# A change to a kernel

A Trainium2 kernel in raw Bass. Each change is traced through the code before it is run; then its result is given, and at the end why.

## The inputs

From the reference program:

~~~python
kernel_name = 'mk_decoder_postln_d1_seqx_r2_d645f7'
~~~

The reference program's inputs, by name, type and shape:

~~~text
x: float32 [32, 100, 512]
ctx_1024: float32 [32, 722, 512]
L0_attn_Wq: float32 [512, 512]
L0_attn_Wk: float32 [512, 512]
L0_attn_Wv: float32 [512, 512]
L0_attn_Wo: float32 [512, 512]
L0_attn_bo: float32 [512]
L0_attn_w: float32 [16]
L0_attn_v: float32 [16]
L0_xattn_Wq: float32 [512, 512]
L0_xattn_bq: float32 [512]
L0_xattn_Wk: float32 [512, 512]
L0_xattn_bk: float32 [512]
L0_xattn_Wv: float32 [512, 512]
L0_xattn_bv: float32 [512]
L0_xattn_Wo: float32 [512, 512]
L0_xattn_bo: float32 [512]
L0_ffn_w_gate: int32 [1536, 512]
L0_ffn_w_up: int32 [1536, 512]
L0_ffn_w_down: int32 [512, 1536]
~~~

## The kernel

This version passes the check below. Parts that the changes do not touch are left out, as marked.

~~~python
from contextlib import ExitStack
import concourse.bass as bass
from concourse import mybir
B, T, S, D, H = 32, 100, 722, 512, 16
HD = D // H
F = 1536
P = 128
KD = D // P
KF = F // P
N = B * T
GT = 640
NG = N // GT
TT = GT // P
# ... lines 14 to 31 left out
def wait_apart(eng, sem, value, passed):
    wait(eng, sem, value)
    eng.sem_inc(passed, 1)
# ... lines 35 to 38 left out
def products(pe, out, terms, chunks, lhs, rhs):
    last = None
    for k in range(chunks):
        for n, (a, b) in enumerate(terms):
            last = pe.matmul(out, lhs(a, k), rhs(b, k),
                             start=(k == 0 and n == 0), stop=(k == chunks - 1 and n == len(terms) - 1))
# ... lines 45 to 51 left out
def split_weights(raws, targets, staging, sem_loaded, sem_high, sem_low, present=0):
# ... lines 53 to 55 left out
    def load(sp, which=every):
# ... lines 57 to 60 left out
    def high(act, which=every, chunks=range(KD)):
        for n in which:
            for k in chunks:
                wait(act, sem_loaded[n % 2], loaded(n))
                act.activation(targets[n][0][:, k, :], staging[n % 2][:, k, :], ACT.Copy).then_inc(sem_high, 1)
    def low(dve, which=every, chunks=range(KD)):
        for n in which:
            for k in chunks:
# ... lines 69 to 73 left out
def phase_qkv(nc, sem, xT, wq, wk, wv, w, v, q_d, k_d, v_d, rhat_d):
    UNITS = 2 * KD * 2 + TT
    RING = 7
    assert UNITS % RING == 0
    with ExitStack() as ctx:
        def sb(name, shape, dt=F32):
            return ctx.enter_context(nc.sbuf_tensor("A_" + name, shape, dt))
        W = [Split(sb, n, [P, KD, D]) for n in ("wq", "wk", "wv")]
        staging = [sb(f"wstage{i}", [P, KD, D]) for i in range(2)]
# ... lines 83 to 85 left out
        vo = [sb(f"v{i}", [P, TT, D]) for i in range(2)]
# ... lines 87 to 92 left out
        x_loaded, x_high, x_low = sem("A_x_loaded"), sem("A_x_high"), sem("A_x_low")
        unit_done, passed = sem("A_unit_done"), sem("A_passed")
# ... lines 95 to 112 left out
        def groups(eng, body):
            body(0, 0)
            body(1, 1)
            with eng.Fori(1, NG // 2) as i:
                for k in range(2):
                    body(2 * i + k, k)
            body(NG - 1, (NG - 1) % 2)
        def unit_out(u, par):
# ... lines 121 to 123 left out
            return vo[par][:, u - 16, :], ps[u % RING][:, 0:D]
        with nc.Block() as block:
# ... lines 126 to 129 left out
            def _(sp):
                x_cols = xT.rearrange("(k p) t -> p k t", p=P)
                def load_x(g):
                    sp.dma_start(xraw[:, :, :], x_cols[:, :, col(g * GT, GT)]).then_inc(x_loaded, 16)
                def store(g, par):
                    for n, dst in ((0, q_d), (1, k_d)):
                        wait_apart(sp, act_out, g * ACTS + 4 * (n + 1), passed)
                        wait_apart(sp, dve_out, g * DVES + 4 * (n + 1), passed)
                        sp.dma_start(dst.rearrange("(m p) t -> p m t", p=P)[:, :, col(g * GT, GT)],
                                     qk[par][n][:, :, :]).then_inc(stored[par], 16)
                    wait_apart(sp, act_out, (g + 1) * ACTS, passed)
                    wait_apart(sp, dve_out, (g + 1) * DVES, passed)
# ... lines 142 to 149 left out
                def body(g, par):
                    if not later(g):
                        return
                    sp.wait_ge(x_low, g)
                    load_x(g)
                    store(g - 1, 1 - par)
# ... lines 156 to 158 left out
                store(NG - 1, (NG - 1) % 2)
                sp.wait_ge(rhat_stored, 16)
                sp.wait_ge(stored[0], 48 * ((NG + 1) // 2))
                sp.wait_ge(stored[1], 48 * (NG // 2))
            @block.gpsimd
            def _(pool):
                def body(g, par):
                    if not later(g):
                        pool.iota(dist_i[:, :], [[-1, T]], base=0, channel_multiplier=1).then_inc(consts, 1)
                        return
                    pool.wait_ge(x_loaded, 16 * g + 16)
                    if not isinstance(g, int) or g > 1:
                        wait_apart(pool, unit_done, (g - 1) * UNITS, passed)
                    pool.tensor_copy(xs[par][0][:, :, :], xraw[:, :, :]).then_inc(x_high, 1)
                    pool.wait_ge(x_high, g)
                    pool.tensor_tensor(xs[par][1][:, :, :], xraw[:, :, :], xs[par][0][:, :, :].bitcast(F32),
                                       ALU.subtract).then_inc(x_low, 1)
# ... lines 176 to 180 left out
            def _(act):
                act.wait_ge(x_loaded, 16)
                for k in range(KD):
                    act.activation(xs[0][0][:, k, :], xraw[:, k, :], ACT.Copy).then_inc(first_high, 1)
# ... lines 185 to 192 left out
                def body(g, par):
                    if not isinstance(g, int) or g > 1:
                        act.wait_ge(stored[par], 24 * (g - par))
                    for u in range(0, UNITS, 2):
                        dst, src = unit_out(u, par)
                        act.wait_ge(unit_done, g * UNITS + u + 1)
                        act.activation(dst, src, ACT.Copy).then_inc(act_out, 1)
                        if not later(g) and u % 4 == 2 and u // 4 < QUADS:
                            table_exp(u // 4)
                groups(act, body)
            @block.vector
            def _(dve):
                dve.wait_ge(x_loaded, 16)
# ... lines 206 to 211 left out
                def table_arguments(m):
# ... lines 213 to 218 left out
                    for h in range(4 * m, 4 * m + 4):
                        dve.tensor_scalar(rhat[:, h, :], dist[:, :], neg_w[:, h:h + 1], vb[:, h:h + 1],
                                          ALU.mult, ALU.add).then_inc(arg_done, 1)
                def table_rest(m):
                    heads, done = rhat[:, 4 * m:4 * m + 4, :], 2 * m
                    dve.wait_ge(arg_exp, m + 2)
                    if m == 0:
                        dve.tensor_scalar(ev[:, :], ev[:, :], 1.0, ISQ, ALU.add, ALU.mult).then_inc(rhat_step, 1)
                    dve.tensor_scalar(heads, heads, 1.0, None, ALU.add).then_inc(arg_done, 1)
# ... lines 228 to 232 left out
                def body(g, par):
                    if not isinstance(g, int) or g > 1:
                        dve.wait_ge(stored[par], 24 * (g - par))
                    for u in range(1, UNITS, 2):
                        dst, src = unit_out(u, par)
                        dve.wait_ge(unit_done, g * UNITS + u + 1)
                        dve.tensor_copy(dst, src).then_inc(dve_out, 1)
                        if not later(g) and u // 4 < QUADS:
                            if u == 1:
                                for m in range(QUADS):
                                    table_arguments(m)
                            if u % 4 == 3:
                                table_rest(u // 4)
                groups(dve, body)
            @block.tensor
            def _(pe):
                def body(g, par):
                    pe.wait_ge(x_low, g + 1)
                    for u in range(UNITS):
                        wait_out(pe, g, u - RING)
                        if not later(g):
                            pe.wait_ge(w_low, KD * (min(u // 8, 2) + 1))
                        x = xs[par]
                        if u < 16:
                            w, m, h = u // 8, u // 2 % 4, u % 2
                            last = products(pe, ps[u % RING][:, 0:HALF], SPLIT, KD,
                                            lambda a, k: W[w][a][:, k, m * P:(m + 1) * P],
                                            lambda b, k: x[b][:, k, h * HALF:(h + 1) * HALF])
                        else:
                            i = u - 16
                            last = products(pe, ps[u % RING][:, 0:D], SPLIT, KD,
                                            lambda a, k: x[a][:, k, i * P:(i + 1) * P],
                                            lambda b, k: W[2][b][:, k, :])
                        last.then_inc(unit_done, 1)
                groups(pe, body)
def phase_self_attention(nc, sem, q_d, k_d, v_d, rhat_d, o_d, next_w, staging):
# ... lines 269 to 271 left out
    with ExitStack() as ctx:
        def sb(name, shape, dt=F32):
            return ctx.enter_context(nc.sbuf_tensor("B_" + name, shape, dt))
        def psum(name):
            return ctx.enter_context(nc.psum_tensor("B_" + name, [P, 512], F32))
        qs = [sb(f"q{i}", [P, QUADS, 2, T]) for i in range(2)]
        kd = [sb(f"kdiag{i}", [P, QUADS, 4, 2, T]) for i in range(2)]
        vs = [sb(f"v{i}", [T, 2, D]) for i in range(2)]
# ... lines 280 to 302 left out
        stored, passed = [sem("B_stored0"), sem("B_stored1")], sem("B_passed")
        def quads(eng, step):
# ... lines 305 to 307 left out
            with eng.Fori(1, PAIRS // 2) as i:
# ... lines 309 to 315 left out
        with nc.Block() as block:
            @block.sync
            def _(sp):
# ... lines 319 to 331 left out
                def load_v(p, par):
                    sp.dma_start(vs[par][:, :, :], v_d[col(p * 2 * T, 2 * T), :].rearrange("(b t) n -> t b n", b=2))\
                      .then_inc(v_loaded[par], 16)
                def store(p, par):
                    wait_apart(sp, o_done, PQ * (p + 1), passed)
# ... lines 337 to 348 left out
                with sp.Fori(0, PAIRS // 2 - 1) as i:
# ... lines 350 to 362 left out
            def _(pool):
# ... lines 364 to 373 left out
                def normalise(n, s):
                    pool.wait_ge(inv_done, n + 1)
                    pool.wait_ge(exp_done, 4 * n + 4)
                    wait(pool, t_done, n - 1)
                    pool.tensor_tensor(pn[s % 2][:, :, :], e[s % 4][:, :, :],
                                       inv[:, s % 4, :].unsqueeze(2).broadcast_to([T, 4, T]), ALU.mult)\
                        .then_inc(norm_done, 1)
                def step(p, par, n, s):
                    if started(n, 2):
                        normalise(n - 2, s - 2)
                quads(pool, step)
                for back in (2, 1):
                    normalise(QUADS * B - back, STEPS - back)
            LAG = 5
            @block.scalar
            def _(act):
# ... lines 390 to 397 left out
                def take_result(p, n, s):
# ... lines 399 to 402 left out
                    act.activation(oo[par][:, :, m, b, :], ps_o[m % 2][:, 0:2 * T].rearrange("p (a t) -> p a t", a=2),
                                   ACT.Copy).then_inc(o_done, 1)
# ... lines 405 to 449 left out
            def _(pe):
# ... lines 451 to 465 left out
                def weighted_sum(p, n, s):
# ... lines 467 to 471 left out
                    for g in range(2):
                        c = (2 * m + g) * 2 * HD
                        last = pe.matmul(ps_o[m % 2][2 * HD * g:2 * HD * (g + 1), 0:2 * T], vs[par][:, b, c:c + 2 * HD],
# ... lines 475 to 489 left out
def phase_norm_and_queries(nc, sem, o_d, x, W, bo, bq, x1_d, cq_d, raws, next_w, staging):
    QU = KD * 2
    with ExitStack() as ctx:
        def sb(name, shape, dt=F32):
            return ctx.enter_context(nc.sbuf_tensor("C_" + name, shape, dt))
        def psum(name):
            return ctx.enter_context(nc.psum_tensor("C_" + name, [P, 512], F32))
        bo_b, bq_c = sb("bo_b", [P, D]), sb("bq_c", [P, KD])
        oraw, os = sb("oraw", [P, KD, GT]), Split(sb, "o", [P, KD, GT])
        xb = sb("xb", [P, TT, D])
        r = [sb(f"r{i}", [P, D]) for i in range(2)]
# ... lines 501 to 505 left out
        x1 = sb("x1", [P, TT, D])
# ... lines 507 to 518 left out
        x_loaded, xb_done = sem("C_x_loaded"), sem("C_xb_done")
# ... lines 520 to 524 left out
        q_stored, passed = sem("C_q_stored"), sem("C_passed")
        def former(n, i):
            return n if i == 0 else n - 1
        with nc.Block() as block:
# ... lines 529 to 531 left out
            def _(sp):
# ... lines 533 to 538 left out
                def load_x(g):
                    if later(g):
                        sp.wait_ge(r_done, TT * g)
                    sp.dma_start(xb[:, :, :], x[col(g * GT, GT), :].rearrange("(i p) n -> p i n", p=P))\
                      .then_inc(x_loaded, 16)
                def store(g):
                    wait_apart(sp, x1_done, TT * (g + 1), passed)
                    sp.dma_start(x1_d[col(g * GT, GT), :].rearrange("(i p) n -> p i n", p=P), x1[:, :, :])\
                      .then_inc(x1_stored, 16)
                def store_q(g):
                    for m in range(KD):
                        for done in (ql_done, qh_done):
                            wait_apart(sp, done, QU * g + 2 * (m + 1), passed)
# ... lines 552 to 556 left out
                sp.dma_start(bo_b[:, :], bo.rearrange("(a n) -> a n", a=1).broadcast_to([P, D])).then_inc(b_loaded, 16)
# ... lines 558 to 563 left out
                def body(g, ahead_x=True, ahead_o=True):
                    store(g + 1)
                    if ahead_x:
                        load_x(g + 2)
                    if ahead_o:
                        load_o(g + 3)
                    store_q(g)
                with sp.Fori(0, NG - 3) as g:
                    body(g)
                body(NG - 3, ahead_o=False)
                body(NG - 2, ahead_x=False, ahead_o=False)
                store_q(NG - 1)
                sp.wait_ge(x1_stored, 16 * NG)
                sp.wait_ge(q_stored, 128 * NG)
            def low_o(eng, g, k):
                eng.wait_ge(o_high, KD * g + k + 1)
                eng.wait_ge(o_loaded[k], 16 * g + 16)
                if later(g):
                    eng.wait_ge(y_done, TT * g)
                eng.tensor_tensor(os[1][:, k, :], oraw[:, k, :], os[0][:, k, :].bitcast(F32),
                                  ALU.subtract).then_inc(o_low, 1)
            @block.gpsimd
            def _(pool):
                pool.memset(minus_half[:, :], -0.5).then_inc(consts, 1)
                pool.memset(ident[:, :], 0.0).then_inc(consts, 1)
                pool.wait_ge(consts, 2)
# ... lines 590 to 605 stand in the diff
                    pool.wait_ge(qf_done, n + 1)
                    if later(g) and u == 0:
                        pool.wait_ge(q_stored, 128 * g)
                    pool.tensor_tensor(qo[1][:, u // 2, u % 2 * HALF:(u % 2 + 1) * HALF], qf[u % 4][:, :],
                                       qo[0][:, u // 2, u % 2 * HALF:(u % 2 + 1) * HALF].bitcast(F32),
                                       ALU.subtract).then_inc(ql_done, 1)
                def body(g, ahead=True):
# ... lines 613 to 619 stand in the diff
                with pool.Fori(1, NG - 2) as g:
                    body(g)
                body(NG - 2, ahead=False)
                for u in range(QU):
                    low_q(NG - 1, u)
            @block.scalar
            def _(act):
                def high_o(g):
                    for k in range(KD):
# ... lines 629 to 631 left out
                        act.activation(os[0][:, k, :], oraw[:, k, :], ACT.Copy).then_inc(o_high, 1)
                def high_x1(g):
                    for i in range(TT):
# ... lines 635 to 638 left out
                        act.activation(x1s[0][:, :, i * P:(i + 1) * P],
                                       ps_t[i % 2][:, :].rearrange("p (k c) -> p k c", k=KD), ACT.Copy)\
                           .then_inc(th_done, 1)
                def high_q(g):
                    for u in range(QU):
# ... lines 644 to 646 left out
                        act.activation(qo[0][:, u // 2, u % 2 * HALF:(u % 2 + 1) * HALF], qf[u % 4][:, :], ACT.Copy)\
                           .then_inc(qh_done, 1)
                def body(g, ahead=True):
                    high_x1(g)
                    if ahead:
                        high_o(g + 2)
                    high_q(g)
# ... lines 654 to 659 left out
                with act.Fori(1, NG - 2) as g:
                    body(g)
                body(NG - 2, ahead=False)
                high_x1(NG - 1)
                high_q(NG - 1)
            @block.vector
            def _(dve):
                def normalise(n, i, s):
                    dve.wait_ge(rstd_done, n + 1)
                    dve.tensor_scalar(x1[:, i, :], r[s][:, :], mv[s][:, 0:1], rstd[s][:, 0:1],
                                      ALU.subtract, ALU.mult).then_inc(x1_done, 1)
                def norm_tile(g, i):
                    n, s = TT * g + i, i % 2
                    dve.wait_ge(y_done, n + 1)
                    dve.wait_ge(xb_done, n + 1)
                    wait(dve, x1_done, former(n, i))
                    dve.tensor_tensor(r[s][:, :], ps_y[s][:, :], xb[:, i, :], ALU.add).then_inc(r_done, 1)
                    dve.wait_ge(r_done, n + 1)
                    dve.bn_stats(stats[s][:, :], r[s][:, :]).then_inc(stat_done, 1)
                    wait_apart(dve, stat_done, n + 1, passed)
                    dve.bn_aggr(mv[s][:, :], stats[s][:, :]).then_inc(mv_done, 1)
                    dve.wait_ge(mv_done, n + 1)
                    dve.tensor_scalar(var_eps[s][:, :], mv[s][:, 1:2], EPS, None, ALU.add).then_inc(eps_done, 1)
                    if later(g) and i == 1:
                        dve.wait_ge(x1_stored, 16 * g)
                    if i:
                        normalise(n - 1, i - 1, 1 - s)
                    if i == TT - 1:
                        normalise(n, i, s)
                def low_x1(g, i):
                    n = TT * g + i
                    dve.wait_ge(t_done, n + 1)
                    dve.wait_ge(th_done, n + 1)
                    dve.tensor_tensor(x1s[1][:, :, i * P:(i + 1) * P],
# ... lines 694 to 727 stand in the diff
                    if i == 0:
                        pe.wait_ge(o_low, KD * (g + 1))
                    n = TT * g + i
                    wait(pe, r_done, former(n, i))
# ... lines 732 to 750 left out
                def body(g):
                    for i in range(TT):
                        transpose_x1(g, i)
                        project_o(g + 1, i)
                    if not later(g):
                        pe.wait_ge(w_low, 2 * KD)
                    project_q(g)
# ... lines 758 to 762 left out
                with pe.Fori(1, NG - 1) as g:
                    body(g)
                for i in range(TT):
                    transpose_x1(NG - 1, i)
                project_q(NG - 1)
def phase_cross_attention(nc, sem, ctxT, cq_d, W, bk, bv, o_d):
    ST = -(-S // P)
    LAST = S - (ST - 1) * P
    KC = (S // 2 + 1, S // 2 - 1)
    SH = S // 2
    PAIRS = H // 2
    KU = 2 * QUADS
    U = KU + ST
    assert U <= H
    with ExitStack() as ctx:
        def sb(name, shape, dt=F32):
            return ctx.enter_context(nc.sbuf_tensor("D_" + name, shape, dt))
        craw = [sb(f"craw{i}", [P, S]) for i in range(2)]
        cs = [Split(sb, f"ctx{i}", [P, KD, S]) for i in range(2)]
        ks = [sb(f"keys{i}", [P, PAIRS, S], F32R) for i in range(2)]
        vs = [sb(f"values{i}", [P, ST, D]) for i in range(2)]
        qs = sb("queries", [P, PAIRS, 2, 2, T], F32R)
        e = [sb(f"e{i}", [T, ST * P]) for i in range(4)]
        pT = [sb(f"pT{i}", [P, ST, QT]) for i in range(2)]
        oo = [sb(f"o{i}", [P, QUADS, 2 * T]) for i in range(2)]
        bk_c, bv_c = sb("bk_c", [P, KD]), sb("bv_c", [P, KD])
        neg_max, rowsum, inv = (sb(n, [T, 4]) for n in ("neg_max", "rowsum", "inv"))
        ident = sb("ident", [P, P])
        ps_s = [ctx.enter_context(nc.psum_tensor(f"D_ps_s{i}", [P, 1024], F32)) for i in range(2)]
        ps_t = [ctx.enter_context(nc.psum_tensor(f"D_ps_t{i}", [P, 512], F32)) for i in range(2)]
# ... lines 793 to 798 stand in the diff
        s_done, max_done, exp_done = sem("D_s_done"), sem("D_max_done"), sem("D_exp_done")
        inv_done, norm_done, t_done = sem("D_inv_done"), sem("D_norm_done"), sem("D_t_done")
        taken, pv_done, o_done = sem("D_taken"), sem("D_pv_done"), sem("D_o_done")
        stored, passed = [sem("D_stored0"), sem("D_stored1")], sem("D_passed")
        def both_banks(s):
            t = ps_s[s % 2][0:T, :]
            return bass.AP(t.tensor, t.offset, [list(t.ap[0]), [513, 2], [1, SH]])
        def batches(eng, step):
# ... lines 807 to 809 left out
            with eng.Fori(1, B // 2 - 1) as i:
# ... lines 811 to 817 left out
            return (u + u // 4) % 2
        def bank_of_quad(h):
            return (h + h // 4 + 1) % 2 if h < U else 1
        def unit_here(b, h):
            return h < U and not (isinstance(b, int) and b == B - 1)
# ... lines 823 to 835 stand in the diff
                            c_rows[bass.ds(b, 1), :, k, :].rearrange("a p t -> (a p) t")
                        sp.dma_start(craw[k % 2][:, :], src).then_inc(c_loaded[k % 2], 16)
                def load_q(b, half):
                    g = slice(PAIRS // 2 * half, PAIRS // 2 * (half + 1))
# ... lines 840 to 844 left out
                                             q_rows[:, j, g, a, col(b * T, T)]).then_inc(q_loaded[half], 16)
                def store(b, par):
                    wait_apart(sp, o_done, QUADS * (b + 1), passed)
                    for r in range(4):
# ... lines 849 to 858 stand in the diff
                load_ctx(1)
                def body(b, par, first, last):
                    if not first:
                        sp.wait_ge(s_done, H * b)
                        load_q(b, 1)
                    if not last:
                        load_ctx(b + 2)
                    if not first:
                        store(b - 1, 1 - par)
                    if not (isinstance(b, int) and b == B - 1):
                        sp.wait_ge(s_done, H * b + H // 2)
                        load_q(b + 1, 0)
                body(0, 0, True, False)
                body(1, 1, False, False)
                with sp.Fori(1, B // 2 - 1) as i:
# ... lines 874 to 881 left out
            def _(pool):
# ... lines 883 to 887 left out
                for i in range(4):
                    pool.memset(e[i][:, S:ST * P], 0.0).then_inc(consts, 1)
                for i in range(2):
                    pool.memset(vs[i][:, ST - 1, :], 0.0).then_inc(consts, 1)
                def split(b, par):
                    for k in range(KD):
# ... lines 894 to 900 stand in the diff
                                           cs[par][0][:, k, :].bitcast(F32), ALU.subtract).then_inc(c_low, 1)
                pool.wait_ge(c_low, KD)
                split(1, 1)
                with pool.Fori(1, B // 2) as i:
# ... lines 905 to 908 left out
            def key_cols(u):
                return (0, KC[0]) if u % 2 == 0 else (KC[0], S)
            @block.scalar
            def _(act):
                def unit(b, par, u):
# ... lines 914 to 923 left out
                    rows = P if i < ST - 1 else LAST
                    if i == 0:
                        wait(act, pv_done, QUADS * (b - 1))
                    act.activation(vs[par][0:rows, i, :], ps_p[bank(u)][0:rows, 0:D], ACT.Copy).then_inc(v_done, 1)
                def take_tiles(b, h):
                    n, quad = H * b + h, QUADS * b + h // 4
                    for half in range(2):
# ... lines 931 to 933 left out
                        act.activation(pT[h // 4 % 2][:, 3 * half:3 * half + 3, h % 4 * T:(h % 4 + 1) * T],
                                       ps_t[half][:, 0:3 * T].rearrange("p (a t) -> p a t", a=3),
                                       ACT.Copy).then_inc(taken, 1)
                def exps(n, h):
# ... lines 938 to 941 left out
                    act.activation(e[h % 4][:, 0:S].rearrange("p (a b) -> p a b", a=2), both_banks(h), ACT.Exp,
                                   bias=neg_max[:, h % 4:h % 4 + 1],
                                   accum_out=rowsum[:, h % 4:h % 4 + 1]).then_inc(exp_done, 1)
                def step(b, par, h):
                    exps(H * b + h, h)
                    if unit_here(b, h):
                        unit(b + 1, 1 - par, h)
# ... lines 949 to 956 stand in the diff
                act.wait_ge(consts, 9)
                for u in range(U):
                    unit(0, 0, u)
                batches(act, step)
# ... lines 961 to 963 left out
            def _(dve):
                def unit(b, par, u):
# ... lines 966 to 968 left out
                    for i, (pair, rows, low_rows) in enumerate(key_rows(u)):
# ... lines 970 to 973 left out
                        dve.scalar_tensor_tensor(
                            ks[par][low_rows, pair, c0:c1], ps_p[bank(u)][rows, 0:c1 - c0], bk_c[rows, u // 2:u // 2 + 1],
                            ks[par][rows, pair, c0:c1].bitcast(F32), ALU.add, ALU.subtract).then_inc(kl_done, 1)
# ... lines 977 to 981 left out
                def normalise(n, h):
                    dve.wait_ge(exp_done, n + 1)
                    wait(dve, norm_done, n - 3)
                    dve.reciprocal(inv[:, h % 4:h % 4 + 1], rowsum[:, h % 4:h % 4 + 1]).then_inc(inv_done, 1)
                    dve.wait_ge(inv_done, n + 1)
                    dve.tensor_scalar(e[h % 4][:, 0:S], e[h % 4][:, 0:S], inv[:, h % 4:h % 4 + 1], None, ALU.mult)\
                       .then_inc(norm_done, 1)
                def take_result(b, par, m, at):
# ... lines 990 to 992 left out
                    dve.tensor_scalar(oo[par][:, m, :], ps_p[bank_of_quad(at)][:, 0:2 * T], bv_c[:, m:m + 1], None, ALU.add)\
                       .then_inc(o_done, 1)
                def step(b, par, h):
# ... lines 996 to 999 left out
                    if started(n, 1):
                        normalise(n - 1, h - 1)
                    if h % 4 == 0 and started(n, 8):
                        if h > 4:
                            take_result(b, par, h // 4 - 2, h - 1)
                        else:
# ... lines 1006 to 1013 stand in the diff
                dve.wait_ge(b_loaded, 32)
                dve.wait_ge(consts, 9)
                for u in range(U):
                    unit(0, 0, u)
                batches(dve, step)
                normalise(H * B - 1, H - 1)
# ... lines 1020 to 1022 left out
            def _(pe):
                def unit_read(b, u):
                    if 0 <= u < KU:
                        pe.wait_ge(kl_done, 2 * (KU * b + u + 1))
                    else:
                        wait(pe, v_done, ST * b + max(u - KU + 1, 0))
                def unit(b, par, u):
# ... lines 1030 to 1034 left out
                    c = cs[par]
# ... lines 1036 to 1040 left out
                    else:
                        i = u - KU
                        rows = P if i < ST - 1 else LAST
                        last = products(pe, ps_p[bank(u)][0:rows, 0:D], SPLIT, KD,
# ... lines 1045 to 1047 left out
                def scores(b, par, n, h):
# ... lines 1049 to 1054 left out
                    for half, (c0, c1) in enumerate(((0, KC[0]), (S - KC[0], S))):
# ... lines 1056 to 1069 left out
                def weighted_sum(b, par, m, at):
                    quad = QUADS * b + m
                    pe.wait_ge(taken, 8 * quad + 8)
                    if m == 0:
                        pe.wait_ge(v_done, ST * (b + 1))
                    out = ps_p[bank_of_quad(at)]
                    for i in range(ST):
                        for g in range(2):
                            c = (2 * m + g) * 2 * HD
                            last = pe.matmul(out[2 * HD * g:2 * HD * (g + 1), 0:2 * T], vs[par][:, i, c:c + 2 * HD],
                                             pT[m % 2][:, i, 2 * T * g:2 * T * (g + 1)],
                                             start=(i == 0), stop=(i == ST - 1), tile_position=(0, 2 * HD * g))
                    last.then_inc(pv_done, 1)
                def step(b, par, h):
# ... lines 1084 to 1087 left out
                    if h % 4 == 3 and started(n, 7):
                        if isinstance(b, int) and b == B - 1:
                            pe.wait_ge(v_done, ST * B)
# ... lines 1091 to 1107 left out
def phase_feed_forward(nc, sem, o_d, x1_d, wo, bo, w_gate, w_up, w_down, out):
    PIECES = 3 * KD
    SLOTS = 4
    with ExitStack() as ctx:
        def sb(name, shape, dt=F32):
            return ctx.enter_context(nc.sbuf_tensor("E_" + name, shape, dt))
        def psum(name):
            return ctx.enter_context(nc.psum_tensor("E_" + name, [P, 512], F32))
# ... lines 1116 to 1121 left out
        wos = Split(sb, "wo", [P, KD, D])
        acts = Split(sb, "acts", [P, KD, GT])
        oraw = sb("oraw", [P, KD, GT])
        x2 = sb("x2", [P, TT, D])
        x1b = [sb(f"x1b{i}", [P, D]) for i in range(2)]
        bo_b = sb("bo_b", [P, D])
        gated = [sb(f"gated{i}", [P, HALF]) for i in range(2)]
        r = {n: sb("r_" + n, [P, D]) for n in "ab"}
# ... lines 1130 to 1133 left out
        y = [sb(f"y{i}", [P, D]) for i in range(2)]
# ... lines 1135 to 1159 left out
        stored, passed = [sem("E_stored0"), sem("E_stored1")], sem("E_passed")
# ... lines 1161 to 1163 left out
        def groups(eng, body):
            body(0)
            with eng.Fori(1, NG - 1) as g:
# ... lines 1167 to 1174 left out
        def place(t, n):
            return t[:, n, :] if n < 2 * KD else t[:, n, :].rearrange("p (a n) -> p a n", n=D)
        with nc.Block() as block:
            @block.sync
            def _(sp):
# ... lines 1180 to 1198 left out
                sp.dma_start(x2[:, 0:KD, :], wo.rearrange("(k p) n -> p k n", p=P)).then_inc(wo_loaded, 16)
                sp.dma_start(bo_b[:, :], bo.rearrange("(a n) -> a n", a=1).broadcast_to([P, D])).then_inc(b_loaded, 16)
# ... lines 1201 to 1203 left out
                for n in range(PIECES):
# ... lines 1205 to 1207 left out
                    sp.dma_start(slot.rearrange("p (a n) -> p a n", n=D) if n >= 2 * KD else slot, piece(n))\
# ... lines 1209 to 1212 left out
                with sp.If(sp.value_load(inexact[0:1, 0:1], min_val=0, max_val=1) == 1):
                    for n in range(PIECES):
                        sp.wait_ge(int_done, PIECES + n)
                        sp.dma_start(w_int[:, 0, :].rearrange("p (a n) -> p a n", n=D) if n >= 2 * KD else
                                     w_int[:, 0, :], piece(n)).then_inc(again_loaded, 16)
                load_o(1)
                def body(g, ahead=True):
                    for i in range(TT):
                        load_x1(g + 1, i)
                        if i == 0 and ahead:
                            load_o(g + 2)
                        store(g, i)
                body(0)
                with sp.Fori(1, NG - 2) as g:
                    body(g)
                body(NG - 2, ahead=False)
                for i in range(TT):
                    store(NG - 1, i)
                sp.wait_ge(stored[0], 16 * ((TT + 1) // 2) * NG)
                sp.wait_ge(stored[1], 16 * (TT // 2) * NG)
            @block.gpsimd
            def _(pool):
# ... lines 1235 to 1240 left out
                def add_bias(g, i):
                    pool.wait_ge(x1_loaded[i % 2], 16 * slot_count(g, i) + 16)
                    pool.tensor_tensor(x1b[i % 2][:, :], x1b[i % 2][:, :], bo_b[:, :], ALU.add).then_inc(x1b_done, 1)
# ... lines 1244 to 1256 left out
                def body(g):
                    low_h(g)
                    for i in range(TT):
                        add_bias(g + 1, i)
                        rstd_of("b", TT * g + i)
                        rstd_of("a", TT * (g + 1) + i)
                for i in range(TT):
                    add_bias(0, i)
# ... lines 1265 to 1269 left out
                low_h(NG - 1)
                for i in range(TT):
                    rstd_of("b", TT * (NG - 1) + i)
            @block.scalar
            def _(act):
                def high_o(g):
# ... lines 1276 to 1278 left out
                    for k in range(KD):
                        act.activation(acts[0][:, k, :], oraw[:, k, :], ACT.Copy).then_inc(o_high, 1)
                def high_x2(g, i):
                    act.wait_ge(t_done, TT * g + i + 1)
                    act.activation(acts[0][:, :, i * P:(i + 1) * P],
                                   ps_t[i % 2][:, :].rearrange("p (k c) -> p k c", k=KD), ACT.Copy)\
                       .then_inc(th_done, 1)
                def silu_and_high(g):
                    def high(u):
                        c, h = unit(u)
                        act.wait_ge(h_done, HU * g + u + 1)
                        act.activation(hs[0][:, c, h * HALF:(h + 1) * HALF], gated[u % 2][:, :], ACT.Copy)\
                           .then_inc(hh_done, 1)
                    for u in range(HU):
# ... lines 1293 to 1297 left out
                        if u == 0:
                            high_x2(g, TT - 1)
# ... lines 1300 to 1303 left out
                act.activation(wos[0][:, :, :], x2[:, 0:KD, :], ACT.Copy).then_inc(wo_high, 1)
                high_o(0)
                def convert(n, source, tile, ready):
                    act.wait_ge(*ready)
                    act.activation(place(tile, n), source.rearrange("p (a n) -> p a n", n=D) if n >= 2 * KD else source,
                                   ACT.Copy).then_inc(int_done, 1)
# ... lines 1310 to 1316 stand in the diff
                    for n in range(PIECES):
                        convert(n, w_int[:, 0, :], w_f32, (again_loaded, 16 * n + 16))
                    act.wait_ge(int_done, 2 * PIECES)
                act.sem_inc(w_ready, 1)
                def body(g):
                    silu_and_high(g)
                    high_o(g + 1)
                    for i in range(TT - 1):
                        high_x2(g + 1, i)
                groups(act, body)
                silu_and_high(NG - 1)
            @block.vector
            def _(dve):
                def add_and_stats(name, n, add):
                    wait(dve, norm_done[name], n)
                    add(r[name][:, :]).then_inc(sum_done[name], 1)
                    dve.wait_ge(sum_done[name], n + 1)
                    dve.bn_stats(stats[name][:, :], r[name][:, :]).then_inc(stat_done[name], 1)
                    wait_apart(dve, stat_done[name], n + 1, passed)
                    dve.bn_aggr(mv[name][:, :], stats[name][:, :]).then_inc(mv_done[name], 1)
                    dve.wait_ge(mv_done[name], n + 1)
                    dve.tensor_scalar(var_eps[name][:, :], mv[name][:, 1:2], EPS, None, ALU.add)\
                       .then_inc(eps_done[name], 1)
                def normalise(name, n, dst):
                    dve.wait_ge(rstd_done[name], n + 1)
                    dve.tensor_scalar(dst, r[name][:, :], mv[name][:, 0:1], rstd[name][:, 0:1],
                                      ALU.subtract, ALU.mult).then_inc(norm_done[name], 1)
                def second_sum(g, i):
# ... lines 1345 to 1347 left out
                    add_and_stats("a", n, lambda dst: dve.tensor_tensor(dst, ps_y[:, :], x1b[i % 2][:, :], ALU.add))
                def third_sum(g, i):
                    n = TT * g + i
                    dve.wait_ge(d_done, n + 1)
                    add_and_stats("b", n, lambda dst: dve.scalar_tensor_tensor(
                        dst, ps_d[:, :], FSCALE, x2[:, i, :], ALU.mult, ALU.add))
                def third_norm(g, i):
                    wait(dve, stored[i % 2], 16 * slot_count(g, i))
                    normalise("b", TT * g + i, y[i % 2][:, :])
                def low_o(g):
                    for k in range(KD):
                        dve.wait_ge(o_high, KD * g + k + 1)
                        dve.wait_ge(o_loaded, 16 * g + 16)
                        dve.tensor_tensor(acts[1][:, k, :], oraw[:, k, :], acts[0][:, k, :].bitcast(F32),
                                          ALU.subtract).then_inc(o_low, 1)
                def low_x2(g, i):
                    n = TT * g + i
                    dve.wait_ge(t_done, n + 1)
                    dve.wait_ge(th_done, n + 1)
                    dve.tensor_tensor(acts[1][:, :, i * P:(i + 1) * P],
                                      ps_t[i % 2][:, :].rearrange("p (k c) -> p k c", k=KD),
                                      acts[0][:, :, i * P:(i + 1) * P].bitcast(F32), ALU.subtract)\
                       .then_inc(tl_done, 1)
                def gate(g):
                    for u in range(HU):
# ... lines 1373 to 1377 left out
                        if u == 0:
                            low_x2(g, TT - 1)
                def body(g):
                    gate(g)
                    low_o(g + 1)
                    for i in range(TT):
                        third_sum(g, i)
                        second_sum(g + 1, i)
                        third_norm(g, i)
                        normalise("a", TT * (g + 1) + i, x2[:, i, :])
                        if i:
                            low_x2(g + 1, i - 1)
                dve.wait_ge(wo_high, 1)
                dve.wait_ge(wo_loaded, 16)
                dve.tensor_tensor(wos[1][:, :, :], x2[:, 0:KD, :], wos[0][:, :, :].bitcast(F32), ALU.subtract)\
                   .then_inc(wo_low, 1)
                dve.wait_ge(wo_low, 1)
                low_o(0)
                for n in range(PIECES):
                    dve.wait_ge(int_loaded[n % SLOTS], 16 * (n // SLOTS) + 16)
                    dve.tensor_reduce(biggest[:, n:n + 1], w_int[:, n % SLOTS, :], AX.X, ALU.max,
# ... lines 1399 to 1407 stand in the diff
                dve.tensor_scalar(inexact[:, :], biggest_all[:, :], EXACT, None, ALU.is_gt).then_inc(flagged, 1)
                groups(dve, body)
                gate(NG - 1)
                for i in range(TT):
                    third_sum(NG - 1, i)
                    third_norm(NG - 1, i)
            @block.tensor
            def _(pe):
# ... lines 1416 to 1422 left out
                def transpose_x2(g, i):
# ... lines 1424 to 1426 left out
                    for k in range(KD):
                        last = pe.transpose(ps_t[i % 2][:, k * P:(k + 1) * P], x2[:, i, k * P:(k + 1) * P],
                                            ident[:, :])
                    last.then_inc(t_done, 1)
                def feed_forward(w, view):
# ... lines 1432 to 1447 left out
                    def down(g, i):
# ... lines 1449 to 1454 left out
                        products(pe, ps_d[:, :], ((0, 0), (1, 0)), KF,
                                 lambda a, k: view(hs[a][:, k, i * P:(i + 1) * P]),
                                 lambda a, k: w[:, 2 * KD + k // 3, k % 3 * D:(k % 3 + 1) * D]).then_inc(d_done, 1)
                    def body(g):
                        gate_and_up(g)
                        for i in range(TT):
                            down(g, i)
                            project_o(g + 1, i)
                            if i:
                                transpose_x2(g + 1, i - 1)
                    groups(pe, body)
                    gate_and_up(NG - 1)
                    for i in range(TT):
                        down(NG - 1, i)
# ... lines 1469 to 1481 left out
def build_decoder(nc, x, xT, ctxT, a_wq, a_wk, a_wv, a_wo, a_bo, a_w, a_v,
                  x_wq, x_bq, x_wk, x_bk, x_wv, x_bv, x_wo, x_bo, w_gate, w_up, w_down, out):
    with ExitStack() as ctx:
        def sem(name):
            return ctx.enter_context(nc.semaphore(name))
        def dram(name, shape):
            return nc.dram_tensor(name, shape, F32, kind="Internal").ap()
        q_d, k_d, v_d = dram("self_q", [D, N]), dram("self_k", [D, N]), dram("self_v", [N, D])
        o_d, x1_d = dram("self_o", [D, N]), dram("x1", [N, D])
        cq_d, co_d = dram("cross_q", [2, D, N]), dram("cross_o", [D, N])
        rhat_d = dram("rhat", [T, H * T])
        def weights(held, names):
            return [Split(lambda n, shape, dt: held.enter_context(nc.sbuf_tensor(n, shape, dt)), n, [P, KD, D])
                    for n in names]
        phase_qkv(nc, sem, xT, a_wq, a_wk, a_wv, a_w, a_v, q_d, k_d, v_d, rhat_d)
        with ExitStack() as outer:
            cross_w = weights(outer, ("cross_wk", "cross_wv"))
            with ExitStack() as inner:
                norm_w = weights(inner, ("self_wo", "cross_wq"))
                staging = [inner.enter_context(nc.sbuf_tensor(f"wstage{i}", [P, KD, D], F32)) for i in range(2)]
# ... lines 1502 to 1506 left out
def kernel(x, ctx_1024, L0_attn_Wq, L0_attn_Wk, L0_attn_Wv, L0_attn_Wo, L0_attn_bo, L0_attn_w, L0_attn_v,
# ... lines 1508 to 1514 left out
    tokens = np.asarray(x).reshape(N, D)
# ... lines 1516 to 1532 left out
    args["out"] = nc.dram_tensor("out_0", [N, D], F32, kind="ExternalOutput").ap()
    build_decoder(nc, **args)
    r = run_bass_kernel_spmd(nc, [arrays], core_ids=[0])
    return r.results[0]["out_0"].reshape(B, T, D)
~~~

## The check

Each version is built for the chip and then run in the instruction-level simulator with its race detector on. The run must end, and the outputs must be finite and agree with the reference within bounds. A version can fail by a data race, a semaphore race, a deadlock, NaN or inf, wrong values, a read of memory that it has not written, or a refusal by the build. The simulator fills memory that was never written with NaN and refuses most reads of bytes that still belong to an earlier tile.

## Change 1, to the kernel above

~~~diff
--- before.py
+++ after.py
@@ -590,16 +590,21 @@
                 pool.affine_select(out=ident[:, :], in_=ident[:, :], compare_op=ALU.not_equal, fill=1.0,
                                    base=0, pattern=[[-1, P]], channel_multiplier=1).then_inc(consts, 1)
                 pool.wait_ge(b_loaded, 32)
+                def add_bias(g, i):
+                    if i == 0:
+                        pool.wait_ge(x_loaded, 16 * g + 16)
+                    pool.tensor_tensor(xb[:, i, :], xb[:, i, :], bo_b[:, :], ALU.add).then_inc(xb_done, 1)
                 def norms(g):
+                    add_bias(g, 0)
+                    add_bias(g, 1)
                     for i in range(TT):
                         n, s = TT * g + i, i % 2
-                        if i == 0:
-                            pool.wait_ge(x_loaded, 16 * g + 16)
-                        pool.tensor_tensor(xb[:, i, :], xb[:, i, :], bo_b[:, :], ALU.add).then_inc(xb_done, 1)
                         pool.wait_ge(eps_done, n + 1)
                         wait(pool, x1_done, former(n, i))
                         pool.tensor_tensor(rstd[s][:, :], var_eps[s][:, :], minus_half[:, :], ALU.pow)\
                             .then_inc(rstd_done, 1)
+                        if i + 2 < TT:
+                            add_bias(g, i + 2)
                 def low_q(g, u):
                     n = QU * g + u
                     pool.wait_ge(qh_done, n + 1)
@@ -613,7 +618,7 @@
                     norms(g + 1)
                     for u in range(QU):
                         low_q(g, u)
-                        if ahead and u % 2 == 0:
+                        if ahead and u % 2 == 0 and u // 2 < KD // 2:
                             low_o(pool, g + 2, u // 2)
                 norms(0)
                 body(0)
@@ -694,34 +699,38 @@
                                       ps_t[i % 2][:, :].rearrange("p (k c) -> p k c", k=KD),
                                       x1s[0][:, :, i * P:(i + 1) * P].bitcast(F32), ALU.subtract)\
                        .then_inc(tl_done, 1)
-                def scale_q(g):
+                def scale_q(g, ahead=True):
                     for u in range(QU):
+                        if ahead and u % 2 == 0 and u // 2 >= KD // 2:
+                            low_o(dve, g + 2, u // 2)
                         n = QU * g + u
                         dve.wait_ge(q_done, n + 1)
                         wait(dve, ql_done, n - 3)
                         dve.tensor_scalar(qf[u % 4][:, :], ps_q[u % 4][:, 0:HALF], bq_c[:, u // 2:u // 2 + 1], ISQ,
                                           ALU.add, ALU.mult).then_inc(qf_done, 1)
-                def body(g):
+                def body(g, ahead=True):
                     for i in range(TT):
                         low_x1(g, i)
                         norm_tile(g + 1, i)
-                    scale_q(g)
+                    scale_q(g, ahead)
                 low_w(dve, [0])
                 for k in range(KD):
                     low_o(dve, 0, k)
                 low_w(dve, [1])
                 for i in range(TT):
+                    if i == TT - 1:
+                        for k in range(KD):
+                            low_o(dve, 1, k)
                     norm_tile(0, i)
-                for k in range(KD):
-                    low_o(dve, 1, k)
                 dve.wait_ge(b_loaded, 32)
                 body(0)
                 low_w(dve, [2, 3])
-                with dve.Fori(1, NG - 1) as g:
+                with dve.Fori(1, NG - 2) as g:
                     body(g)
+                body(NG - 2, ahead=False)
                 for i in range(TT):
                     low_x1(NG - 1, i)
-                scale_q(NG - 1)
+                scale_q(NG - 1, ahead=False)
             @block.tensor
             def _(pe):
                 def project_o(g, i):
@@ -793,6 +802,7 @@
         ps_p = [ctx.enter_context(nc.psum_tensor(f"D_ps_p{i}", [P, 512], F32)) for i in range(2)]
         b_loaded, consts = sem("D_b_loaded"), sem("D_consts")
         c_loaded = [sem("D_c_loaded0"), sem("D_c_loaded1")]
+        first_loaded = [sem(f"D_first_loaded{k}") for k in range(KD)]
         c_high, c_low = sem("D_c_high"), sem("D_c_low")
         q_loaded = [sem("D_q_loaded0"), sem("D_q_loaded1")]
         u_done, kh_done, kl_done, v_done = sem("D_u_done"), sem("D_kh_done"), sem("D_kl_done"), sem("D_v_done")
@@ -823,13 +833,16 @@
         def started(n, back):
             return not (isinstance(n, int) and n < back)
         with nc.Block() as block:
+            spare = vs[1][:, :, :].rearrange("p a n -> p (a n)")
+            first_raw = [craw[0][:, :], craw[1][:, :], spare[:, 0:S], spare[:, S:2 * S]]
+            assert 2 * S <= (ST - 1) * D
             @block.sync
             def _(sp):
                 c_rows = ctxT.rearrange("b (k p) t -> b p k t", p=P)
                 o_rows = o_d.rearrange("(m p) t -> p m t", p=P)
                 q_rows = cq_d.rearrange("a (g j r) t -> r j g a t", j=2, r=HD)
-                def load_ctx(b, chunks=range(KD)):
-                    for k in chunks:
+                def load_ctx(b):
+                    for k in range(KD):
                         n = KD * b + k
                         wait(sp, c_low, n - 1)
                         src = c_rows[b, :, k, :] if isinstance(b, int) else \
@@ -849,10 +862,10 @@
                         sp.dma_start(o_rows[HD * r:HD * r + HD, :, col(b * T, T)],
                                      oo[par][HD * r:HD * r + HD, :, (r % 2) * T:(r % 2) * T + T])\
                           .then_inc(stored[par], 16)
-                load_ctx(0, (0, 1))
+                for k in range(KD):
+                    sp.dma_start(first_raw[k], c_rows[0, :, k, :]).then_inc(first_loaded[k], 16)
                 sp.dma_start(bk_c[:, :], bk).then_inc(b_loaded, 16)
                 sp.dma_start(bv_c[:, :], bv).then_inc(b_loaded, 16)
-                load_ctx(0, (2, 3))
                 sp.wait_ge(consts, 2)
                 load_q(0, 0)
                 load_q(0, 1)
@@ -894,7 +907,7 @@
                         n = KD * b + k
                         if k == 0:
                             wait(pool, u_done, U * (b - 1))
-                        wait_apart(pool, c_loaded[k % 2], 32 * b + 16 * (k // 2) + 16, passed)
+                        wait_apart(pool, c_loaded[k % 2], 32 * (b - 1) + 16 * (k // 2) + 16, passed)
                         pool.tensor_copy(cs[par][0][:, k, :], craw[k % 2][:, :]).then_inc(c_high, 1)
                         pool.wait_ge(c_high, n + 1)
                         pool.tensor_tensor(cs[par][1][:, k, :], craw[k % 2][:, :],
@@ -949,8 +962,8 @@
                     if started(H * b + h, 2):
                         take_tiles(b, h - 2)
                 def high_ctx(k):
-                    act.wait_ge(c_loaded[k % 2], 16 * (k // 2) + 16)
-                    act.activation(cs[0][0][:, k, :], craw[k % 2][:, :], ACT.Copy).then_inc(c_high, 1)
+                    act.wait_ge(first_loaded[k], 16)
+                    act.activation(cs[0][0][:, k, :], first_raw[k], ACT.Copy).then_inc(c_high, 1)
                 for k in range(KD):
                     high_ctx(k)
                 act.wait_ge(b_loaded, 32)
@@ -1006,8 +1019,8 @@
                             take_result(b - 1, 1 - par, QUADS - 2 + h // 4, (h - 1) % H)
                 def low_ctx(k):
                     dve.wait_ge(c_high, k + 1)
-                    dve.wait_ge(c_loaded[k % 2], 16 * (k // 2) + 16)
-                    dve.tensor_tensor(cs[0][1][:, k, :], craw[k % 2][:, :], cs[0][0][:, k, :].bitcast(F32),
+                    dve.wait_ge(first_loaded[k], 16)
+                    dve.tensor_tensor(cs[0][1][:, k, :], first_raw[k], cs[0][0][:, k, :].bitcast(F32),
                                       ALU.subtract).then_inc(c_low, 1)
                 for k in range(KD):
                     low_ctx(k)
@@ -1310,7 +1323,7 @@
                 for n in range(PIECES):
                     convert(n, w_int[:, n % SLOTS, :], w_f32r, (int_loaded[n % SLOTS], 16 * (n // SLOTS) + 16))
                     if n in (3, 5, 7, 9):
-                        high_x2(0, (n - 3) // 2)
+                        high_x2(0, n // 2 - 1)
                 act.wait_ge(flagged, 1)
                 act.wait_ge(int_done, PIECES)
                 with act.If(act.value_load(inexact[0:1, 0:1], min_val=0, max_val=1) == 1):
@@ -1399,9 +1412,10 @@
                                       apply_absolute_value=True).then_inc(int_max, 1)
                     if n in (1, 3, 5, 7, 9):
                         second_sum(0, n // 2)
-                        normalise("a", n // 2, x2[:, n // 2, :])
-                        if n > 1:
-                            low_x2(0, n // 2 - 1)
+                    if n in (2, 4, 6, 8, 10):
+                        normalise("a", n // 2 - 1, x2[:, n // 2 - 1, :])
+                        if n > 2:
+                            low_x2(0, n // 2 - 2)
                 dve.wait_ge(int_max, PIECES)
                 dve.tensor_reduce(biggest1[:, :], biggest[:, :], AX.X, ALU.max).then_inc(all_max, 1)
                 dve.wait_ge(all_max, 2)
~~~

### Trace

1. The hunks in order, with NG=5, TT=5, KD=4, QU=8, S=722, ST=6, D=512.
- C gpsimd `norms`: `add_bias` on `xb` runs two tiles ahead (`x_loaded`, `xb_done`).
- C gpsimd `body`: `low_o` keeps only k=0,1.
- C vector: `scale_q` takes `low_o(dve, g + 2, k)` for k=2,3 (`os[1]`, `oraw`, `o_low`). `low_o(dve, 1, k)` moves before `norm_tile(0, 4)`. The loop is peeled at NG-2.
- D: four semaphores `first_loaded`. Context 0 lands in `craw[0]`, `craw[1]` and two pieces of `vs[1]`. `load_ctx(0, …)` is gone and `c_loaded` counts drop by 32.
- E: the `high_x2` index is rewritten. `normalise("a", …)` and `low_x2` move one piece later.

2. `add_bias`. For one group the order is add 0, add 1, rstd 0, add 2, rstd 1, add 3, rstd 2, add 4, rstd 3, rstd 4. `xb_done` still counts tiles 0..4 in order, all on gpsimd. Can a reload overtake? `load_x` has `sp.wait_ge(r_done, TT * g)`, which requires all five reads of the previous group, each following its add. The only load wait, at i=0, still precedes everything in the group. This closes.

3. The moved `low_o(dve, 1, k)` waits `o_high` 5..8, `o_loaded[k]` 32 and `y_done` 5. `y_done` 5 is `project_o(0, 4)`, which waits `r_done` 3; the vector engine has by then run tiles 0..3, so `r_done` reaches 4. It would hang only if act's `high_o(1)` or the load of group 1 needed tile 4 first. Those prologue lines are left out. The printed `store(g + 1)`, `load_x(g + 2)`, `load_o(g + 3)` order gives no reason for that, but does not settle it.

4. Trip counts of the split `low_o`. Vector: `body(0)` gives group 2, the loop g=1,2 gives groups 3 and 4, and `body(3, ahead=False)` gives none. Gpsimd has the same g values. Chunks 0,1 on gpsimd and 2,3 on vector are each done once, on disjoint slices. The operands are in SBUF, legal on both engines.

5. Does the vector engine stall for ever at u=4? For g=0, `low_o(dve, 2, 2)` needs `o_high` 11 and `y_done` 10. Act runs `high_x1(g)`, `high_o(g + 2)`, then `high_q(g)`, so `o_high` does not need this scale. `y_done` 10 was already waited for by `norm_tile(1, 4)`. No cycle shows.

6. What does `o_low` mean now? Before, groups 0 and 1 were counted by vector and later groups by gpsimd, in chunk order. Now two engines count one group at once. Take g=0, with `o_low` at 8. Gpsimd does `low_q(0, 0)` (waits `qf_done` 1 and `qh_done` 1), then chunk 0, later chunk 1. Vector does u=0..3; at u=3 `wait(dve, ql_done, n - 3)` asks for 0. It then does chunk 2 before the u=4 wait. `o_high` is complete before act even starts `high_q(0)`. So nothing makes vector's chunk 2 follow gpsimd's chunk 0: the increment taking `o_low` from 8 to 9 may belong to chunk 0 or to chunk 2. Chunks 1 and 3 are similarly loose: vector at u=6 has waited only for `ql_done` 2 at u=5, which is compatible with gpsimd not having issued chunk 1. The Trainium skill says the engines run in parallel and synchronise only through semaphores, so no order comes from elsewhere.

7. Who waits on `o_low`? `project_o` waits `pe.wait_ge(o_low, KD * (g + 1))`, for instance 12. Group 3's increments wait `y_done` 15, after this wait, so all twelve are needed and PE's data is safe. The last increment meeting it may come from either engine. The other user is the reload of `oraw[:, k, :]`. It must follow the read in `low_o`, and with `o_loaded[k]` kept per chunk a count between 9 and 12 would be the natural gate. Those lines are left out. A gate by intermediate count would no longer identify the chunk, and `oraw[:, 0, :]` could be refilled while gpsimd still has to read it. A gate at the whole group's count would protect the data.

8. `spare` in D. `vs[1]` holds 3072 elements per partition; the pieces are 0:722 and 722:1444. The assert reads 1444 ≤ 2560. The memset `vs[i][:, ST - 1, :]` covers 2560:3072, which is disjoint. Act first writes `vs[1]` in `unit(1, 1, u)` for u ≥ 8, after PE has made unit products from `cs[0]`. Those need `c_low`, which follows vector's read of `first_raw`, which waited `c_high` from act's read. The exact PE wait is left out, but the old code needed it for `cs[0][1]` as well.

9. `c_loaded` counts. For b=1 the loads bring 16 then 32 on each parity; the new wait is `32 * (b - 1) + 16 * (k // 2) + 16` = 16 then 32. For b=2 it is 48 then 64. Reload of `craw[0]` for n=4 waits `c_low` 3, and its only earlier reader, chunk 0, counted 1. `craw[1]` for n=5 waits 4. Gpsimd starts counting only after `pool.wait_ge(c_low, KD)`. These match.

10. Each `first_loaded[k]` has one DMA and waits for the full 16, as the skill's DMA rule asks. The semaphore total cannot be formed from the printed lines.

11. E: n//2-1 for n=3,5,7,9 is 0..3, as before. Vector order: sum 0 at piece 1, norm 0 at 2, sum 1 at 3, norm 1 and low 0 at 4, up to norm 4 and low 3 at 10; PIECES is 12. Sum i waits `norm_done["a"]` i, supplied one piece earlier. Act's `high_x2(0, 0)` after piece 3 needs norm 0 from piece 2; vector's low 0 at piece 4 needs act's piece 3. Load 4 reuses slot 0, freed by piece 0 on both engines. Low 3 at 10 needs act's piece 9, whose norm 3 is at 8. No cycle appears.

12. Weighing. D and E balance in values and bytes. The riskiest change is `o_low`, counted by two unordered engines: its intermediate values can be met by different increments. PE's full-group wait protects its own data; the deciding reload wait is unseen, so a pass remains quite possible. If this fails, a semaphore race on `o_low` is expected first, with a data race on `oraw` as its consequence.

Verdict before the run: it fails with a semaphore race (chance of passing: 43 in 100).

### Result

The version passed the check.

## Why change 1 passed

A near version failed with a semaphore race:

~~~text
SemaphoreRace: Activation (I-6237) waits for semaphore $175 D_c_loaded0 >= 16, which can be met by SP (I-5744) (incremented it to 16) and also by SP (I-5746) (incremented it to 32): on hardware the wait may pass after either.
~~~

From that version to this one:

~~~diff
--- before.py
+++ after.py
@@ -803,4 +803,5 @@
         b_loaded, consts = sem("D_b_loaded"), sem("D_consts")
         c_loaded = [sem("D_c_loaded0"), sem("D_c_loaded1")]
+        first_loaded = [sem(f"D_first_loaded{k}") for k in range(KD)]
         c_high, c_low = sem("D_c_high"), sem("D_c_low")
         q_loaded = [sem("D_q_loaded0"), sem("D_q_loaded1")]
@@ -863,5 +864,5 @@
                           .then_inc(stored[par], 16)
                 for k in range(KD):
-                    sp.dma_start(first_raw[k], c_rows[0, :, k, :]).then_inc(c_loaded[k % 2], 16)
+                    sp.dma_start(first_raw[k], c_rows[0, :, k, :]).then_inc(first_loaded[k], 16)
                 sp.dma_start(bk_c[:, :], bk).then_inc(b_loaded, 16)
                 sp.dma_start(bv_c[:, :], bv).then_inc(b_loaded, 16)
@@ -907,5 +908,5 @@
                         if k == 0:
                             wait(pool, u_done, U * (b - 1))
-                        wait_apart(pool, c_loaded[k % 2], 32 * b + 16 * (k // 2) + 16, passed)
+                        wait_apart(pool, c_loaded[k % 2], 32 * (b - 1) + 16 * (k // 2) + 16, passed)
                         pool.tensor_copy(cs[par][0][:, k, :], craw[k % 2][:, :]).then_inc(c_high, 1)
                         pool.wait_ge(c_high, n + 1)
@@ -962,5 +963,5 @@
                         take_tiles(b, h - 2)
                 def high_ctx(k):
-                    act.wait_ge(c_loaded[k % 2], 16 * (k // 2) + 16)
+                    act.wait_ge(first_loaded[k], 16)
                     act.activation(cs[0][0][:, k, :], first_raw[k], ACT.Copy).then_inc(c_high, 1)
                 for k in range(KD):
@@ -1019,5 +1020,5 @@
                 def low_ctx(k):
                     dve.wait_ge(c_high, k + 1)
-                    dve.wait_ge(c_loaded[k % 2], 16 * (k // 2) + 16)
+                    dve.wait_ge(first_loaded[k], 16)
                     dve.tensor_tensor(cs[0][1][:, k, :], first_raw[k], cs[0][0][:, k, :].bitcast(F32),
                                       ALU.subtract).then_inc(c_low, 1)
~~~

The near version broke at the first context load in D. All four chunks are now issued by SP with no wait between them, since each has its own buffer in `first_raw`. The near version counted them on two semaphores, `c_loaded[k % 2]`, so chunks 0 and 2 were in flight on `D_c_loaded0` together. Act's wait for 16 could then be met by either increment, as its message says of SP (I-5744) and SP (I-5746). The message does not name chunks, but 16 and 32 are the first two counts of that semaphore, and chunks 0 and 2 are the first two loads on it.

`first_loaded[k]` gives each DMA its own semaphore and one wait value, 16. The Trainium skill's DMA page states the same rule for the chip: two DMAs in flight on one semaphore can fill each other's count, so each needs its own.

The later loads still share `c_loaded` safely. For n=6, `wait(sp, c_low, n - 1)` needs 5, which gpsimd reaches only after its wait for 16 on n=4's load. Dropping the first four loads makes `32 * (b - 1) + 16 * (k // 2) + 16` give 16 and 32 for b=1, matching what is loaded. The landing space is clear too: 1444 of the 2560 elements ahead of the memset in `vs[1]`.

The trace in hindsight. Step 12 went wrong, building on step 6. The order of the `o_low` increments is indeed loose, but a race needs a wait that can pass after different increments. The only printed wait, `pe.wait_ge(o_low, KD * (g + 1))`, asks for whole groups: 12 for group 2. Group 3's increments need `y_done` 15, which follows that wait, so all twelve are required in any order. Step 7 established exactly this, yet step 12 still ranked a semaphore race first, on the strength of a wait at an intermediate count that no printed line contains.

Step 10 reached the decisive point, one DMA per `first_loaded[k]`, in a single line without asking what sharing would have done. Step 9 had the counts right but did not say why 16 and 32 on one `c_loaded` are not confusable: the n=6 load is held by `c_low` 5 until the wait for 16 has passed. The named second fault, on `oraw`, was not reported in the passing version.

To carry over. When loads that used to be spaced by a buffer wait are issued together, check that each has its own semaphore, that every wait on a shared one needs all the increments in flight on it, or that the next load on it is held until the previous wait has passed or the previous load has made its full increment. Increments from two engines in loose order do not race at a wait that needs all of them.
